# A change to a kernel

A Trainium2 kernel in raw Bass. Each change is traced through the code before it is run; then its result is given, and at the end why.

## The inputs

The reference program's inputs, by name, type and shape:

~~~text
L0_attn_x: float32 [8, 512, 128]
L0_attn_W_q: float32 [128, 128]
L0_attn_b_q: float32 [128]
L0_attn_W_k: float32 [128, 128]
L0_attn_b_k: float32 [128]
L0_attn_W_v: float32 [128, 128]
L0_attn_b_v: float32 [128]
L0_attn_W_o: float32 [128, 128]
L0_attn_b_o: float32 [128]
L0_attn_rel_k_table: float32 [5, 8]
L0_attn_rel_v_table: float32 [5, 8]
L0_ffn_Wqkv: float32 [6, 128, 3072]
L0_ffn_q_scale: float32 [6, 64]
L0_ffn_k_scale: float32 [6, 64]
L0_ffn_Wo: float32 [6, 1024, 128]
L0_ffn_ln_g: float32 [6, 128]
L0_ffn_ln_b: float32 [6, 128]
L0_ffn_W1: float32 [6, 128, 682]
L0_ffn_b1: float32 [6, 682]
L0_ffn_W2: float32 [6, 341, 128]
L0_ffn_b2: float32 [6, 128]
~~~

## The kernel

This version passes the check below. Parts that the changes do not touch are left out, as marked.

~~~python
from contextlib import ExitStack
import numpy as np
import concourse.bass as bass
from concourse import mybir
from concourse.alu_op_type import AluOpType as ALU
F32 = mybir.dt.float32
F32R = mybir.dt.float32r
BF16 = mybir.dt.bfloat16
I32 = mybir.dt.int32
ACT = mybir.ActivationFunctionType
X = mybir.AxisListType.X
P = 128
B, N, D = 8, 512, 128
TPS = N // P
H = 16
HA = D // H
HB = 64
INNER = H * HB
W = 32
NW = P // W
PAIRS = H // 2
# ... lines 22 to 27 left out
HB1 = HB + 1
# ... lines 29 to 31 left out
C_MQ = C_ROPE + 4 * TPS * HB
C_MQ0 = C_MQ + 2 * W
C_FAR = C_MQ0 + 2 * W
C_FART = C_FAR + P
C_SEL = C_FART + P
# ... lines 37 to 41 left out
def constants():
    c = np.zeros((P, NCONST), np.float32)
    c[:, C_ID:C_ID + P] = np.eye(P, dtype=np.float32)
    half = np.arange(0, HB, 2, dtype=np.float32)
    inv_freq = (np.float32(1.0) / np.float32(10000.0) ** (half / np.float32(HB))).astype(np.float32)
    t = np.arange(N, dtype=np.float32)
    freqs = (t[:, None] * inv_freq[None, :]).astype(np.float32)
    base = ((half + np.float32(0.4 * HB)) / np.float32(1.4 * HB)).astype(np.float32)
    power = ((t - N // 2) / np.float32(W // 2)).astype(np.float32)
# ... lines 51 to 57 left out
    rope = np.stack(tables).astype(np.float32).reshape(4, TPS, P, HB).transpose(2, 0, 1, 3)
    c[:, C_ROPE:C_MQ] = rope.reshape(P, -1)
    r, k2 = np.arange(P)[:, None] % W, np.arange(2 * W)[None, :]
    shut = np.where((k2 < r) | (k2 > r + W), MASKED, 0.0)
    c[:, C_MQ:C_MQ + 2 * W] = shut
    first = (np.arange(P)[:, None] % (2 * W) < W) & (k2 < W)
    c[:, C_MQ0:C_MQ0 + 2 * W] = np.where(first, MASKED, shut)
    far = np.where(np.arange(P)[None, :] >= np.arange(P)[:, None], MASKED, 0.0)
    c[:, C_FAR:C_FAR + P] = far
    row, query = np.arange(P)[:, None] % (2 * W), np.arange(P)[None, :]
    c[:, C_SEL:C_SEL + P] = np.where(query < W, query == row, query % W + W == row)
# ... lines 69 to 78 left out
def bc(ap, where, n):
    ap = ap.unsqueeze(where)
    return ap.broadcast_to([n if i == where else m for i, m in enumerate(ap.shape)])
def rsqrt_steps(eng, sem, count, y, x, half_x, tmp, steps=3):
# ... lines 83 to 113 left out
def rsqrt_beside(eng, sem, count, y, x, seeds, tmp, steps=3):
# ... lines 115 to 128 left out
for name, columns in (("w_pad", 2 * H * 4 * HA), ("w_all", 3 * D), ("wo", D), ("bias", 4 * D), ("rel", 2 * 3 * HA),
                      ("b_pad", 2 * (H // 4)), ("r_pad", 1)):
    end = max((place.stop for place in PARAMS.values()), default=0)
    PARAMS[name] = slice(end, end + columns)
NPARAMS = PARAMS["r_pad"].stop
def parameters(Wq, bq, Wk, bk, Wv, bv, Wo, bo, rel_k, rel_v):
    G = 4
# ... lines 136 to 142 left out
    rows = [np.broadcast_to(b.reshape(H // G, G, 1, HA), (H // G, G, 4, HA)).reshape(H // G, P).T for b in (bq, bk)]
    p[:, PARAMS["b_pad"]] = np.concatenate(rows, 1)
    p[:, PARAMS["r_pad"]] = np.tile(rel_k[0], P // HA)[:, None]
    return p
def relative_attention(nc, x, const, params, state, total, rank):
    with ExitStack() as ctx:
        sb = lambda n, s, d=F32: ctx.enter_context(nc.sbuf_tensor(n, s, d))
        sem = lambda n: ctx.enter_context(nc.semaphore(n))
        G = 4
# ... lines 152 to 167 left out
        par = sb("a_par", [P, NPARAMS])
        w_pad = par[:, PARAMS["w_pad"]].rearrange("p (i h r d) -> p i h r d", i=2, h=H, r=4)
        w_all, wo = par[:, PARAMS["w_all"]], par[:, PARAMS["wo"]]
        bias = par[:, PARAMS["bias"]].rearrange("p (i d) -> p i d", i=4)
        rel = par[:, PARAMS["rel"]].rearrange("p (i r d) -> p i r d", i=2, r=3)
        b_pad = par[:, PARAMS["b_pad"]].rearrange("p (i n) -> p i n", i=2)
        r_pad = par[:, PARAMS["r_pad"]]
# ... lines 175 to 224 left out
        slots, m_turns, last = {}, {}, [(0, 0)] * 3
        def has_slot(name, operations):
            k = len(slots) % 3
            fills, used = last[k]
            slots[name] = (k, fills + 1, used, used + operations)
            last[k] = (fills + 1, used + operations)
# ... lines 231 to 249 left out
        for y in range(GROUPS):
            s, p = divmod(y, NG)
            for j in range(PIECES):
                naturals_take(y + 1, j)
                has_slot(("turn", y, j), 1)
# ... lines 255 to 272 left out
        def bank(name, a=None):
# ... lines 274 to 301 left out
        def _(sp):
            for s in range(B):
                sp.dma_start(normed[:, s, :, :], x[s].rearrange("(t p) d -> p t d", p=P)).then_inc(x_in[s], 16)
                if s == 0:
                    sp.dma_start(par[:], params).then_inc(par_in, 16)
# ... lines 307 to 312 left out
        def _(pool):
# ... lines 314 to 316 left out
            def join_queries(y):
                wait_used(pool, ("proj", y, 0))
                if y >= NG:
                    wait_used(pool, ("turn", y - NG, PIECES - 1))
                pool.tensor_tensor(qT[:, y % NG, :], high[:, 0, :].bitcast(F32), lowT[:, 0, :], ALU.add).then_inc(joined, 1)
            def join_keys(y):
                wait_used(pool, ("proj", y, 1))
                for r in range(G):
                    rows = slice(32 * r, 32 * (r + 1))
                    pool.wait_ge(joined, JOINS * y + 1 + r)
                    pool.tensor_tensor(kT[rows, y % NG, r, 1:N], high[rows, 1, 0:N - 1].bitcast(F32), lowT[rows, 1, 0:N - 1],
                                       ALU.add).then_inc(joined, 1)
                pool.wait_ge(joined, JOINS * (y + 1))
            def add_bias(s):
                pool.wait_ge(xo_in, 16 * s + 16)
                pool.tensor_tensor(xo[:], xo[:], bc(bias[:, 3, :], 1, TPS), ALU.add).then_inc(xo_made, 1)
# ... lines 333 to 340 left out
            def near_values(s):
# ... lines 342 to 344 left out
                for i in range(2):
                    pool.tensor_tensor(per_tile_head(pv_near[:, i, :, :]), per_tile_head(near[:, s % 2, :, 2 + 2 * i, :]),
                                       bc(p01[:, i, :, :], 3, HA), ALU.mult).then_inc(pool_chain, 1)
# ... lines 348 to 359 left out
            for n, (i, r) in enumerate(((0, 2), (1, 2), (0, 1), (1, 1))):
                pool.tensor_tensor(per_head(near_bias[:, 1 + n, :]), per_head(bias[:, 1 + i, :]),
                                   bc(rel[:, i, r, :], 1, H), ALU.add).then_inc(bias_made, 1)
            pool.wait_ge(bias_made, 5)
            pool.tensor_tensor(per_head(far_v_bias), per_head(far_v_bias), bc(rel[:, 1, 0, :], 1, H),
# ... lines 365 to 367 left out
            pool.tensor_tensor(b_low[:], b_pad[:], bc(part[:, 0:2], 2, NG), ALU.mult).then_inc(bias_made, 1)
            pool.wait_ge(bias_made, 8)
            pool.tensor_tensor(b_low[:], b_low[:], bc(rank["const"][:, C_ONE:C_ONE + 2], 2, NG), ALU.add).then_inc(bias_made, 1)
            pool.tensor_tensor(b_pad[:], b_pad[:], bc(part[:, 2:4], 2, NG), ALU.mult).then_inc(bias_made, 1)
# ... lines 372 to 394 left out
        def _(pe):
# ... lines 396 to 401 left out
            def project(y, i):
                s, g = divmod(y, NG)
                me = ("proj", y, i)
                wait_slot(pe, me)
                if g == 0:
                    wait_m_used(pe, ("x", s))
                pe.matmul(bank(me, 0), w_pad[:, i, G * g:G * (g + 1), :, :].rearrange("p h r d -> p (h r d)"),
                          xT[:, 1:N + 1], start=True, stop=True).then_inc(filled(me), 1)
# ... lines 410 to 416 left out
            def shut(target, mask):
                pe.matmul(target, rank["id_bf"][:], bc(mask, 1, target.shape[1]) if len(target.shape) == 3 else mask,
                          start=True, stop=False, skip_group_check=True)
            def score(target, left, right):
                return pe.matmul(target, left, right, start=False, stop=True, skip_group_check=True)
# ... lines 422 to 447 left out
            def turned(y, j):
                me = ("turn", y, j)
# ... lines 450 to 469 left out
            def values(y, kt):
                s, g = divmod(y, NG)
                for j in ((0, 1), (2, 3), (4,), ())[kt]:
                    wait_used(pe, ("turn", y, j))
# ... lines 474 to 480 left out
                for r in range(G):
                    done = pe.matmul(O[32 * r:32 * (r + 1), P * kt:N], va[:, s % 2, kt, G * g + r, :], probs[:, r, at:at + n],
                                     start=(kt == 0), stop=(kt == 2), skip_group_check=True)
# ... lines 484 to 491 left out
            def turn_sums(s, i):
# ... lines 493 to 497 left out
                for g in range(NG):
                    at = 144 * (i % 2) + 36 * g
                    done = pe.matmul(bank(me, i // 2)[:, at:at + 36], sumsT[:, g, P * TILES[i]:P * (TILES[i] + 1)], keep,
                                     start=True, stop=True, skip_group_check=True)
# ... lines 502 to 517 left out
            for i in range(2):
                project(0, i)
# ... lines 520 to 522 left out
            for y in (1, 2):
                for i in range(2):
                    project(y, i)
# ... lines 526 to 530 left out
            for y in range(GROUPS):
                s, p = divmod(y, NG)
                for j in range(PIECES):
# ... lines 534 to 547 left out
                    if j == 2 and y + 3 < GROUPS:
                        project(y + 3, 0)
# ... lines 550 to 555 left out
                if y + 3 < GROUPS:
                    project(y + 3, 1)
# ... lines 558 to 567 left out
        def _(act):
# ... lines 569 to 583 left out
            def weights(y, j):
                me = ("turn", y, j)
# ... lines 586 to 634 left out
        def _(dve):
# ... lines 636 to 647 left out
            def maximum(y, j):
                me = ("nat", y, j)
                wait_filled(dve, me)
                pair = maxima[:, y % 2, 2 * (j % 2):2 * (j % 2) + 2, :]
                if j < 2:
                    target, source = pair[:, :, 4], bank(me)
                elif j < 4:
                    target, source = pair[:, :, 0:4], bank(me).rearrange("p a (t c) -> p a t c", t=TPS)
                else:
                    target, source = maxima[:, y % 2, :, 5], bank(me).rearrange("p a (h c) -> p (a h) c", h=2)
                dve.tensor_reduce(target, source, X, ALU.max).then_inc(used(me), 1)
            def near_scores(s):
                for i in range(2):
                    dve.wait_ge(prods, 2 * s + i + 1)
                    dve.tensor_reduce(s01[:, i, :, :], per_tile_head(prod[:, i, :, :]), X, ALU.add).then_inc(s01_ready, 1)
# ... lines 663 to 668 left out
            def negate_maxima(y):
                s, g = divmod(y, NG)
                heads = slice(G * g, G * (g + 1))
                for j in range(PIECES):
                    wait_used(dve, ("nat", y, j))
                dve.tensor_reduce(maxima[:, y % 2, :, 6], maxima[:, y % 2, :, 0:3], X, ALU.max).then_inc(top_ready, 1)
# ... lines 675 to 686 left out
            def less_maxima(y):
                wait_m_filled(dve, ("neg", y))
                if y >= 2:
                    wait_used(dve, ("turn", y - 2, PIECES - 1))
                dve.tensor_tensor(qm[:, y % 2, :], qT[:, y % NG, :].bitcast(F32), M[:], ALU.add).then_inc(m_used, 1)
            def normalize(s):
# ... lines 693 to 698 left out
                halves = lambda v: v.rearrange("p (a t) h -> p a (t h)", a=2)
                dve.tensor_tensor(halves(den[:]), o[:, :, :, HA], halves(p_sum[:]), ALU.add).then_inc(used(me), 1)
# ... lines 701 to 706 left out
                dve.tensor_tensor(per_tile_head(on[:]), per_tile_head(on[:]), bc(rden[:], 3, HA), ALU.mult).then_inc(fin, 1)
# ... lines 708 to 711 left out
            def norm(first, last, chained):
                for i in range(first, last):
# ... lines 714 to 716 left out
                dve.wait_ge(stats_made, last)
                for i in range(first, last):
                    dve.bn_aggr(mv[:, i, :], stats[:, i, :]).then_inc(mv_made, 1)
                dve.wait_ge(mv_made, last)
                now = slice(first, last)
# ... lines 722 to 725 left out
                for i in range(first, last):
                    dve.tensor_scalar(tiles[:, i, :], tiles[:, i, :], mv[:, i, 0:1], rstd[:, i:i + 1],
                                      ALU.subtract, ALU.mult).then_inc(norm_made, 1)
# ... lines 729 to 733 left out
            for r in range(G):
                rows = slice(32 * r, 32 * (r + 1))
                dve.tensor_copy(kT[rows, :, r, 0], rank["const"][rows, C_SHUT:C_SHUT + 1].broadcast_to([32, NG])).then_inc(filled_in, 1)
# ... lines 737 to 766 left out
def windowed_layers(nc, Wqkv, qs, ks, Wout, ln_g, ln_b, W1, b1, W2, b2, state, total, rank, out):
    with ExitStack() as ctx:
        sb = lambda n, s, d=F32: ctx.enter_context(nc.sbuf_tensor(n, s, d))
        sem = lambda n: ctx.enter_context(nc.semaphore(n))
        VALUES = 3
        w_hi, w_lo = sb("w_hi", [P, 3 * INNER], F32R), sb("w_lo", [P, 3 * INNER], F32R)
        w_out = sb("w_out", [P, PAIRS, D])
        qk_scale = sb("qk_scale", [P, 4, HB])
        rope = sb("rope", [P, 4, TPS, HB])
# ... lines 776 to 790 left out
        qT = sb("qT", [P, PAIRS, P])
        kT = sb("kT", [P, 2, PAIRS, W + P])
        va = sb("va", [P, VALUES, 2, PAIRS, HB1])
        vs = sb("vs", [P, 2, 3, PAIRS, HB1])
        m = sb("m", [P, 2, PAIRS])
        shared = sb("shared", [P, 3, INNER])
        e = shared[:, 0, :].rearrange("p (j r k) -> p j r k", j=PAIRS, r=2)
        pw = shared[:, 1, :].rearrange("p (j r k) -> p j r k", j=PAIRS, r=2)
        pT = shared[:, 2, :].rearrange("p (j q) -> p j q", j=PAIRS)
        hT = shared[:].rearrange("p a (b n) -> p (a b) n", b=2).rearrange("p (a j) n -> p a j n", a=2)
        rden = sb("rden", [P, 2, PAIRS])
        on = sb("on", [P, PAIRS, 2, HB])
        oT = sb("oT", [P, PAIRS, P])
        credit = sb("credit", [P, 48])
        zeros = sb("zeros", [P, PAIRS, W])
# ... lines 806 to 812 left out
        PS = ctx.enter_context(nc.psum_tensor("PS", [P, 8, 512], F32))
        ident = rank["const"][:, C_ID:C_ID + P]
        mask_bf, mean_w = rank["mask_bf"], rank["mean_w"]
        sel_bf = mask_bf[:, C_SEL - C_MQ:C_SEL - C_MQ + P]
        mask_q = {t: mask_bf[:, 2 * W * (t == 0):2 * W * (t == 0) + 2 * W] for t in range(TPS)}
# ... lines 818 to 822 left out
        VS_IN = 16 * 8
        THIRDS = (2, 1, 0)
        def placed(par, w):
            return ((0, None, 1, 2), (0, 1, 2, None))[par][w]
# ... lines 827 to 829 left out
        vs_in = [sem("vs_in0"), sem("vs_in1")]
        out_done = sem("out_done")
        hi_made, lo_made, rope_made = sem("hi_made"), sem("lo_made"), sem("rope_made")
        hi1_made, lo1_made = sem("hi1_made"), sem("lo1_made")
        xh_made, xl_made = sem("xh_made"), sem("xl_made")
        q_mm, k_mm, v_mm = sem("q_mm"), sem("k_mm"), sem("v_mm")
        sqq_made, sqk_made = sem("sqq_made"), sem("sqk_made")
        rq_made, rk_made = sem("rq_made"), sem("rk_made")
        ss_made = sem("ss_made")
        half_made, ln_made, seed_made, rn_more = sem("half_made"), sem("ln_made"), sem("seed_made"), sem("rn_more")
        addq_made, addk_made = sem("addq_made"), sem("addk_made")
        qn_made, kn_made = sem("qn_made"), sem("kn_made")
        carried = sem("carried")
# ... lines 843 to 849 stand in the diff
        pt_mm, pT_made = sem("pt_mm"), sem("pT_made")
        pv_begun, s_begun, carry_begun = sem("pv_begun"), sem("s_begun"), sem("carry_begun")
        pv_mm = sem("pv_mm")
        rden_made, on_made = sem("rden_made"), sem("on_made")
        ot_mm = sem("ot_mm")
        oT_made = sem("oT_made")
        y_mm = sem("y_mm")
        attn_done = sem("attn_done")
        fsf_made, mean_mm, cen_made = sem("fsf_made"), sem("mean_mm"), sem("cen_made")
        sqf_made, var_mm, f_chain, rb_mm = sem("sqf_made"), sem("var_mm"), sem("f_chain"), sem("rb_mm")
        xn_made, fh_made, fl_made = sem("xn_made"), sem("fh_made"), sem("fl_made")
        g_mm, a_mm = sem("g_mm"), sem("a_mm")
        gel_made, h_made = sem("gel_made"), sem("h_made")
# ... lines 863 to 874 left out
        def at(T, back, n, i):
            return n * (T - back + CREDIT) + i
# ... lines 877 to 879 left out
            if t == 0:
                return s, 1
            if t == 2 and not (isinstance(s, int) and s == B - 1):
                return s + 1, 0
            return None
        def half_source(s, half, rows):
            first = N // 2 * half + (1 if rows.start == 0 else 0)
            return state[rows, bass.ds(s, 1), first:first + N // 2].rearrange("p a n -> p (a n)")
        def halves(lay, s, half):
            return 2 * (lay * B + s) + half
        def half_free(eng, lay, s, half):
            eng.wait_ge(v_mm, 2 * (lay * (B * TPS) + s * TPS + 2 * half - 2 + CREDIT))
        def number(lay, s, t):
# ... lines 893 to 898 stand in the diff
            eng.wait_ge(xh_made, 2 * halves(lay, s, half) + 2)
            cols = slice(N // 2 * half, N // 2 * (half + 1))
            for n, rows in enumerate((slice(0, 64), slice(64, P))):
                if n:
                    eng.wait_ge(xl_made, 2 * halves(lay, s, half) + 1)
                eng.tensor_tensor(xl[rows, cols], half_source(s, half, rows), xh[rows, cols].bitcast(F32),
                                  ALU.subtract).then_inc(xl_made, 1)
        def third(i):
            return slice(INNER * i, INNER * (i + 1))
        def last_projected(eng, lay):
            eng.wait_ge(v_mm, 2 * (lay * (B * TPS) + CREDIT))
        def feed_forward(eng, step):
            for i in range(B // 2):
                step(i, i + 1 if i + 1 < B // 2 else None)
        @block.sync
        def _(sp):
            def load_out(lay):
                sp.dma_start(w_out[:], Wout[bass.ds(lay, 1), :, :].rearrange("a (j p) d -> p (a j) d", p=P)).then_inc(wout_in, 16)
            def load_attention(lay):
# ... lines 918 to 920 left out
                for i, v in enumerate((qs, ks)):
                    v = v[bass.ds(lay, 1), :]
                    wide = v.broadcast_to([P, HB])
# ... lines 924 to 939 left out
            def layer(lay, prefetch):
                def slot(lay, s, t, ages):
                    T = number(lay, s, t)
                    sm, tm = before(s, t)
                    if 1 in ages:
                        sp.wait_ge(v_made, at(T, 1, 2, 2))
                        sp.wait_ge(pv_mm, at(T, 3, 2, 2))
                        now, here, last = tm % 2, room(s, t, 1), room(s, t, 2)
                        for par in range(2):
                            r = 2 * W * par
                            for to, tile, row, n in [(r, last, P - W, W)] + [(r + W, here, 0, W)]:
                                sp.dma_start(vs[to:to + n, now, 0, :, :], va[row:row + n, tile, par, :, :]).then_inc(vs_in[now], 16)
                            for w in range(1, NW):
                                k = placed(par, w)
                                if k is not None:
                                    sp.dma_start(vs[r:r + 2 * W, now, k, :, :],
                                                 va[W * (w - 1):W * (w + 1), here, par, :, :]).then_inc(vs_in[now], 16)
# ... lines 957 to 960 left out
                sp.wait_ge(qt_mm, 2 * (lay * (B * TPS) + B * TPS + CREDIT))
# ... lines 962 to 977 left out
        def _(pool):
# ... lines 979 to 986 left out
            def scale_rope(lay):
                pool.wait_ge(scale_in, 96 * lay + 96)
                pool.wait_ge(rk_made, 2 * (lay * (B * TPS) + CREDIT))
                pool.wait_ge(rq_made, 2 * (lay * (B * TPS) + CREDIT))
                for i in range(4):
                    pool.tensor_tensor(rope[:, i, :, :],
                                       rank["const"][:, C_ROPE + i * TPS * HB:C_ROPE + (i + 1) * TPS * HB].rearrange("p (t d) -> p t d", t=TPS),
                                       bc(qk_scale[:, i, :], 1, TPS), ALU.mult).then_inc(rope_made, 1)
            def rope_and_scale(lay, s, t):
# ... lines 996 to 1000 left out
                def scale(i, added, done):
                    pool.wait_ge(added, at(T, 0, 1, 1))
                    h = mine[:, i, :].rearrange("p (h d) -> p h d", h=H)
                    pool.tensor_tensor(h, h, bc(rn[:, H * i:H * (i + 1)], 2, HB), ALU.mult).then_inc(done, 1)
                add(1, rk_made, addk_made)
                add(0, rq_made, addq_made)
# ... lines 1007 to 1009 left out
                scale(0, addq_made, qn_made)
                scale(1, addk_made, kn_made)
                new = next_half(s, t)
                if new is not None:
                    pool.wait_ge(kn_made, at(T, 0, 1, 1))
                    split_rest(pool, lay, *new)
                    pool.wait_ge(xl_made, 2 * halves(lay, *new) + 2)
            def layer(lay, follows):
# ... lines 1018 to 1021 left out
                def slot(lay, s, t, ages):
                    T = number(lay, s, t)
                    if 1 in ages:
                        pool.wait_ge(kT_made, at(T, 2, 2, 2))
                        pool.wait_ge(s_mm, at(T, 3, 1, 1))
                        pool.sem_inc(carry_begun, 1)
                        pool.tensor_copy(kT[:, 1 - t % 2, :, 0:W], kT[:, t % 2, :, P:P + W]).then_inc(carried, 1)
                    if list(ages) == CLOSING:
                        norm(0)
                    if 0 in ages:
                        rope_and_scale(lay, s, t)
                    if (s, t) == (2, 3):
                        pool.wait_ge(hi1_made, lay + 1)
                        pool.tensor_tensor(w1_lo[:], w1_raw[:], w1_hi[:].bitcast(F32), ALU.subtract).then_inc(lo1_made, 1)
                attention(pool, lay, slot)
                def step(old, new):
# ... lines 1038 to 1041 left out
                    if follows and old == 1:
                        last_projected(pool, lay + 1)
                        for n, i in enumerate(THIRDS):
                            pool.wait_ge(hi_made, 3 * (lay + 1) + n + 1)
                            pool.tensor_tensor(w_lo[:, third(i)], w_raw[:, third(i)], w_hi[:, third(i)].bitcast(F32),
                                               ALU.subtract).then_inc(lo_made, 1)
# ... lines 1048 to 1058 left out
        def _(pe):
            def split_matmul(out, hi, lo, w_hi, w_lo):
                pe.matmul(out, hi, w_hi, start=True, stop=False)
                pe.matmul(out, lo, w_hi, start=False, stop=False)
                return pe.matmul(out, hi, w_lo, start=False, stop=True)
            def project(i, c, bank, t, done):
                cols = slice(INNER * i + 512 * c, INNER * i + 512 * (c + 1))
                split_matmul(PS[:, bank, :], xh[:, P * t:P * (t + 1)], xl[:, P * t:P * (t + 1)],
                             w_hi[:, cols], w_lo[:, cols]).then_inc(done, 1)
            def turn(bank, source, done):
                for j in range(4):
                    last = pe.transpose(PS[:, bank, P * j:P * (j + 1)], source(j), ident)
                last.then_inc(done, 1)
            def score_pairs(t, pairs):
                for pair in pairs:
# ... lines 1074 to 1080 stand in the diff
                return last
            def mix_values(s, t, c, done):
                for pair in range(4 * c, 4 * (c + 1)):
                    for par in range(2):
                        rows = slice(2 * W * par, 2 * W * (par + 1))
                        for w in range(NW):
                            k = placed(par, w)
                            v = va[rows, room(s, t), par, pair, :] if k is None else vs[rows, t % 2, k, pair, :]
                            last = pe.matmul(PS[W * w:W * (w + 1), (0, 2)[c] + par, HB1 * (pair % 4):HB1 * (pair % 4 + 1)],
                                             pT[rows, pair, W * w:W * (w + 1)], v, start=True, stop=True,
                                             skip_group_check=True)
                last.then_inc(done, 1)
            def slot(lay, s, t, ages):
                T = number(lay, s, t)
                (s1, tile1), (s2, tile2) = before(s, t, 1), before(s, t, 2)
                project_new, score, mix = 0 in ages, 1 in ages, 2 in ages
                closing, ending = list(ages) == CLOSING, list(ages) == LAST
# ... lines 1098 to 1104 stand in the diff
                    pe.wait_ge(qn_made, at(T, 1, 1, 1))
                    if project_new:
                        pe.wait_ge(rk_made, at(T, 0, 2, c + 1))
                    turn(4 + c, lambda j: roped(0)(4 * c + j), qt_mm)
                def turn_k(c):
                    pe.wait_ge(kn_made, at(T, 1, 1, 1))
                    if mix:
                        pe.wait_ge(on_made, at(T, 2, 2, 1))
                    turn(c, lambda j: roped(1)(4 * c + j), kt_mm)
                def turn_mixed(c):
                    if score:
                        pe.wait_ge(qT_made, at(T, 1, 2, c + 1))
# ... lines 1117 to 1141 stand in the diff
                if closing:
                    pe.wait_ge(v_made, at(T, 1, 2, 2))
                    pe.wait_ge(rq_made, at(T, 1, 2, 2))
                    for a in range(2):
                        mean(lay, 0, a, 6 + a)
                if ending:
                    pe.wait_ge(ffw_in, FFW_IN * lay + FFW_IN)
# ... lines 1149 to 1171 stand in the diff
                if ending:
                    pe.wait_ge(xn_made, 2 * lay * B + 3)
                    hidden(lay, 0, 0, 1)
                if score:
                    if s == 0 and t == 1:
                        pe.wait_ge(ffn_done, lay * B + B)
                    turn_k(0)
                if mix:
                    turn_mixed(0)
                if closing:
                    for a in range(2):
                        spread(lay, 0, a, 6 + a)
                if score:
                    turn_k(1)
                if mix:
                    turn_mixed(1)
                if ending:
# ... lines 1189 to 1206 stand in the diff
                i, c, bank = OPENING[n]
                if n == 0:
                    pe.wait_ge(xl_made, 2 * halves(lay, 0, 0) + 2)
                if c == 0:
                    pe.wait_ge(lo_made, 3 * lay + {2: 1, 1: 2, 0: 3}[i])
                if n == 1:
                    pe.wait_ge(fl_made, lay * B)
                if n == 2:
                    pe.wait_ge(v_made, at(T, 0, 2, 1))
                if n in (3, 4):
                    pe.wait_ge(rk_made, at(T, 0, 2, n - 2))
                if n == 5:
                    pe.wait_ge(rq_made, at(T, 0, 2, 1))
                project(i, c, bank, 0, {2: v_mm, 1: k_mm, 0: q_mm}[i])
            def mean(lay, i, a, bank):
                pe.wait_ge(fsf_made, 2 * (lay * B + i * 2 + a) + 2)
                pe.matmul(PS[:, bank, :], mean_w[:], fsf[:, a, 0:N], start=True, stop=True).then_inc(mean_mm, 1)
            def variance(lay, i, a, bank):
                pe.wait_ge(sqf_made, lay * B + i * 2 + a + 1)
                for t in range(TPS):
                    last = pe.matmul(PS[:, bank, TPS * a + t:TPS * a + t + 1], sqf[:, a, P * t:P * (t + 1)], mean_w[:, 0:1],
                                     start=True, stop=True, skip_group_check=True)
                last.then_inc(var_mm, 1)
            def spread(lay, i, a, bank):
                pe.wait_ge(f_chain, (lay * (B // 2) + i + 1) * RN_OPS)
                for t in range(TPS):
                    last = pe.transpose(PS[:, bank, P * t:P * (t + 1)],
                                        rstd[:, TPS * a + t:TPS * a + t + 1].broadcast_to([P, P]), ident)
                last.then_inc(rb_mm, 1)
            def hidden(lay, i, a, j):
# ... lines 1237 to 1240 left out
                for k, (sem_read, done) in enumerate(((gel_made, g_mm), (h_made, a_mm))):
                    bank = 4 + (6 * a + 2 * j + k) % 4
                    pe.wait_ge(sem_read, 3 * U + j + 1)
                    cols = slice(FF * (1 - k) + o, FF * (1 - k) + o + w)
                    split_matmul(PS[0:w, bank, :], w1_hi[:, cols], w1_lo[:, cols], fh[:, a, :], fl[:, a, :]).then_inc(done, 1)
            def output(lay, i, a):
# ... lines 1247 to 1249 left out
                for j, (o, w) in enumerate(FC):
                    last = pe.matmul(PS[:, a, :], w2[0:w, j, :], hT[0:w, a, j, :], start=(j == 0), stop=(j == 2))
                last.then_inc(y2_mm, 1)
# ... lines 1253 to 1299 left out
            for s in range(B):
# ... lines 1301 to 1303 left out
                for t in range(TPS):
                    last = pe.transpose(PS[:, 2 + s % 4, P * t:P * (t + 1)], state[:, s, 1 + P * t:1 + P * (t + 1)], ident)
                last.then_inc(out_mm, 1)
        @block.scalar
        def _(act):
# ... lines 1309 to 1315 left out
            def split_half(lay, s, half):
                half_free(act, lay, s, half)
                act.wait_ge(ffn_done, lay * B + s + 1)
                act.wait_ge(xl_made, 2 * halves(lay, s, half))
                cols = slice(N // 2 * half, N // 2 * (half + 1))
                for rows in (slice(0, 64), slice(64, P)):
                    copy(xh[rows, cols], half_source(s, half, rows)).then_inc(xh_made, 1)
# ... lines 1323 to 1331 left out
            def square(T, i, c, bank, projected, done):
                act.wait_ge(projected, at(T, 0, 2, c + 1))
                act.wait_ge(ss_made, at(T, 1, 2, i + 1))
                act.activation(sq[:, i, 512 * c:512 * (c + 1)], PS[:, bank, :], ACT.Square).then_inc(done, 1)
            def values(lay, s, t, c, bank):
                T = number(lay, s, t)
                act.wait_ge(pv_mm, at(T, 3, 2, 2))
                if s * TPS + t >= 2:
                    act.wait_ge(vs_in[t % 2], VS_IN * (lay * (B * 2) + s * 2 + t // 2))
                act.wait_ge(v_mm, at(T, 0, 2, c + 1))
                copy(va[:, room(s, t), :, 4 * c:4 * (c + 1), 0:HB],
                     PS[:, bank, :].rearrange("p (j r d) -> p r j d", j=4, r=2)).then_inc(v_made, 1)
            def opening(lay, n):
                i, c, bank = OPENING[n]
                if i == 2:
                    values(lay, 0, 0, c, bank)
                else:
                    square(number(lay, 0, 0), i, c, bank, (q_mm, k_mm)[i], (sqq_made, sqk_made)[i])
            def slot(lay, s, t, ages):
                T = number(lay, s, t)
                p = t % 2
                def weigh(c):
                    act.wait_ge(pt_mm, at(T, 3, 2, c + 1))
                    act.wait_ge(e_made, at(T, 2, 2, c + 1))
                    act.activation(pw[:, 4 * c:4 * (c + 1), :, :], e[:, 4 * c:4 * (c + 1), :, :], ACT.Exp).then_inc(pw_made, 1)
                ending = list(ages) == LAST
                def pairs(buffer, c, bank, done):
                    copy(buffer[:, 4 * c:4 * (c + 1), :], PS[:, bank, :].rearrange("p (j q) -> p j q", j=4)).then_inc(done, 1)
                def turned_weights(c):
                    act.wait_ge(pv_mm, at(T, 3, 2, c + 1))
                    act.wait_ge(pt_mm, at(T, 2, 2, c + 1))
                    pairs(pT, c, 2 + c, pT_made)
                def turned_k(c):
                    act.wait_ge(s_mm, at(T, 3, 1, 1))
                    act.wait_ge(carried, at(T, 2, 1, 1))
                    act.wait_ge(kt_mm, at(T, 1, 2, c + 1))
                    copy(kT[:, 1 - p, 4 * c:4 * (c + 1), W:],
                         PS[:, c, :].rearrange("p (j q) -> p j q", j=4)).then_inc(kT_made, 1)
                def turned_q(c):
# ... lines 1371 to 1388 stand in the diff
                    turned_weights(1)
                if 0 in ages:
                    square(T, 0, 1, 7, q_mm, sqq_made)
                if 1 in ages:
                    turned_q(0)
                    turned_q(1)
                if 0 in ages:
                    values(lay, s, t, 1, 6)
                if 1 in ages:
                    turned_k(0)
                if 2 in ages:
                    act.wait_ge(y_mm, at(T, 3, 1, 1))
                    if ending:
                        gate(lay, 0, 0, 0)
                    for c in range(2):
                        if c and 1 in ages:
                            turned_k(1)
                        act.wait_ge(ot_mm, at(T, 2, 2, c + 1))
                        pairs(oT, c, (0 if ending else 4) + c, oT_made)
# ... lines 1408 to 1410 left out
                elif 1 in ages:
                    turned_k(1)
                if 0 in ages:
# ... lines 1414 to 1423 left out
            def gate(lay, i, a, j):
# ... lines 1425 to 1428 left out
                act.activation(gel[0:w, (3 * a + j) % 2, :], PS[0:w, 4 + (6 * a + 2 * j) % 4, :], ACT.Gelu,
# ... lines 1430 to 1467 left out
        def _(dve):
            def center(lay, i, a, bank):
# ... lines 1470 to 1472 left out
                dve.tensor_tensor(cen[:, a, :], fsf[:, a, 0:N], PS[:, bank, :], ALU.subtract).then_inc(cen_made, 1)
            def deviations(lay, i, bank):
                V = lay * (B // 2) + i
                dve.wait_ge(var_mm, lay * B + i * 2 + 2)
                dve.tensor_scalar(var[:], PS[:, bank, 0:2 * TPS], 1e-5, None, ALU.add).then_inc(f_chain, 1)
                dve.wait_ge(f_chain, V * RN_OPS + 1)
                rsqrt_beside(dve, f_chain, V * RN_OPS + 1, rstd[:], var[:], seeds[:], f_tmp[:])
            def norm(lay, i, a, bank):
# ... lines 1481 to 1483 left out
                dve.tensor_tensor(cen[:, a, :], cen[:, a, :], PS[:, bank, :], ALU.mult).then_inc(xn_made, 1)
# ... lines 1485 to 1489 left out
                dve.tensor_tensor(fl[:, a, :], cen[:, a, :], fh[:, a, :].bitcast(F32), ALU.subtract).then_inc(fl_made, 1)
            def swapped(a):
                return bass.AP(a.tensor, a.offset + 32, [list(a.ap[0]), [64, 8], [-32, 2], [1, 32]])
            def rope_half(T, t, i, c, bank, squared, turned, added, done):
                dve.wait_ge(squared, at(T, 0, 2, c + 1))
                dve.wait_ge(turned, at(T, 2, 2, 2))
                dve.wait_ge(added, at(T, 1, 1, 1))
                src = PS[:, bank, :].rearrange("p (h d) -> p h d", h=8)
                cols = slice(512 * c, 512 * (c + 1))
                o1 = t1[:, t % 2, i, cols].rearrange("p (h d) -> p h d", h=8)
                o2 = t2[:, i, cols].rearrange("p (h d) -> p h d", h=8)
                dve.tensor_tensor(o1, src, bc(rope[:, 2 * i, t, :], 1, 8), ALU.mult)
                dve.tensor_tensor(o2.rearrange("p h (a d) -> p h a d", a=2), swapped(PS[:, bank, :]),
                                  bc(rope[:, 2 * i + 1, t, :].rearrange("p (a d) -> p a d", a=2), 1, 8),
                                  ALU.mult).then_inc(done, 1)
            def square_sum(T, i, squared):
                dve.wait_ge(squared, at(T, 0, 2, 2))
                dve.tensor_reduce(ss[:, H * i:H * (i + 1)], sq[:, i, :].rearrange("p (h d) -> p h d", h=H),
                                  X, ALU.add).then_inc(ss_made, 1)
# ... lines 1509 to 1512 left out
            def opening(lay, n):
                T = number(lay, 0, 0)
                i, c, bank = OPENING[n]
                if n == 1:
                    dve.wait_ge(rope_made, 4 * lay + 4)
                    dve.wait_ge(lo_made, 3 * lay + 3)
                if i == 1:
                    rope_half(T, 0, 1, c, bank, sqk_made, kt_mm, addk_made, rk_made)
                if i == 0:
                    rope_half(T, 0, 0, c, bank, sqq_made, qt_mm, addq_made, rq_made)
            def lengths(T):
                square_sum(T, 0, sqq_made)
                square_sum(T, 1, sqk_made)
                half_squares(T)
            def slot(lay, s, t, ages):
# ... lines 1528 to 1544 stand in the diff
                        center(lay, 0, a, 6 + a)
                if ending:
                    norm(lay, 0, 1, 7)
                if 0 in ages:
                    rope_half(T, t, 1, 0, 4, sqk_made, kt_mm, addk_made, rk_made)
                    rope_half(T, t, 1, 1, 5, sqk_made, kt_mm, addk_made, rk_made)
# ... lines 1551 to 1556 stand in the diff
                        dve.wait_ge(ot_mm, at(T, 3, 2, c + 1))
                        bank = (0, 2)[c]
                        o = PS[:, bank:bank + 2, 0:4 * HB1].rearrange("p r (j e) -> p r j e", e=HB1)
                        js = slice(4 * c, 4 * (c + 1))
                        dve.reciprocal(rden[:, :, js], o[:, :, :, HB]).then_inc(rden_made, 1)
                        dve.wait_ge(rden_made, 2 * (T - 2) + c + 1)
# ... lines 1563 to 1572 stand in the diff
                if 2 in ages:
                    dve.wait_ge(y_mm, at(T, 2, 1, 1))
                    dve.wait_ge(ffn_done, lay * B + s2 + 1)
                    now = state[:, bass.ds(s2, 1), 1 + P * tile2:1 + P * (tile2 + 1)]
                    dve.tensor_tensor(now, PS[:, 2 if ending else 4, 0:P].unsqueeze(1), now, ALU.add).then_inc(attn_done, 1)
                if ending:
                    hidden(lay, 0, 0, 2)
            def hidden(lay, i, a, j):
                U = lay * B + i * 2 + a
                o, w = FC[j]
                dve.wait_ge(a_mm, 3 * U + j + 1)
                dve.wait_ge(gel_made, 3 * U + j + 3)
                dve.scalar_tensor_tensor(hT[0:w, a, j, :], PS[0:w, 4 + (6 * a + 2 * j + 1) % 4, :],
                                         b1c[0:w, 0, j:j + 1], gel[0:w, (3 * a + j) % 2, :],
                                         ALU.add, ALU.mult).then_inc(h_made, 1)
            def feed(lay, follows):
# ... lines 1589 to 1591 left out
                def finish(i, a):
# ... lines 1593 to 1597 left out
                    dve.scalar_tensor_tensor(now, PS[:, a, :], b2c[:, 0:1], now, ALU.add, ALU.add).then_inc(ffn_done, 1)
# ... lines 1599 to 1634 left out
            tile_counts = ((v_mm, 2), (pv_mm, 2), (attn_done, 1), (oT_made, 2), (on_made, 2), (y_mm, 1), (ot_mm, 2),
                           (qt_mm, 2), (kt_mm, 2), (k_mm, 2), (q_mm, 2), (sqq_made, 2), (sqk_made, 2), (rq_made, 2),
                           (rk_made, 2), (addq_made, 1), (addk_made, 1), (ss_made, 2), (qn_made, 1), (kn_made, 1),
                           (carried, 1), (qT_made, 2), (kT_made, 2), (v_made, 2), (s_mm, 1), (e_made, 2), (pw_made, 2),
                           (pt_mm, 2), (pT_made, 2))
# ... lines 1640 to 1643 left out
            for n, i in enumerate(THIRDS):
                dve.wait_ge(hi_made, n + 1)
                dve.tensor_tensor(w_lo[:, third(i)], w_raw[:, third(i)], w_hi[:, third(i)].bitcast(F32),
                                  ALU.subtract).then_inc(lo_made, 1)
# ... lines 1648 to 1655 left out
            for s in range(B):
                dve.wait_ge(out_mm, s + 1)
                dve.tensor_tensor(total[:, s, :, :], PS[:, 2 + s % 4, :].rearrange("p (t d) -> p t d", t=TPS),
# ... lines 1659 to 1685 left out
~~~

## The check

Each version is built for the chip and then run in the instruction-level simulator with its race detector on. The run must end, and the outputs must be finite and agree with the reference within bounds. A version can fail by a data race, a semaphore race, a deadlock, NaN or inf, wrong values, a read of memory that it has not written, or a refusal by the build. The simulator fills memory that was never written with NaN and refuses most reads of bytes that still belong to an earlier tile.

## Change 1, to the kernel above

~~~diff
--- before.py
+++ after.py
@@ -843,7 +843,7 @@
         qt_mm, kt_mm = sem("qt_mm"), sem("kt_mm")
         qT_made, kT_made = sem("qT_made"), sem("kT_made")
         v_made = sem("v_made")
-        s_mm = sem("s_mm")
+        s0_mm, s_mm = sem("s0_mm"), sem("s_mm")
         m_made = sem("m_made")
         e_made = sem("e_made")
         pw_made = sem("pw_made")
@@ -893,6 +893,8 @@
             return lay * (B * TPS) + s * TPS + t
         def before(s, t, n=1):
             return (s, t - n) if t >= n else (s - 1, t - n + TPS)
+        def after(s, t):
+            return (s, t + 1) if t + 1 < TPS else (s + 1, 0)
         def split_rest(eng, lay, s, half):
             half_free(eng, lay, s, half)
             eng.wait_ge(ffn_done, lay * B + s + 1)
@@ -1074,7 +1076,7 @@
                     for w in range(NW):
                         for par in range(2):
                             rows = slice(HB * par, HB * (par + 1))
-                            last = pe.matmul(PS[W * w:W * (w + 1), 2 + par, 2 * W * pair:2 * W * (pair + 1)],
+                            last = pe.matmul(PS[W * w:W * (w + 1), (2, 0)[pair // 4] + par, 2 * W * (pair % 4):2 * W * (pair % 4 + 1)],
                                              qT[rows, pair, W * w:W * (w + 1)],
                                              kT[rows, t % 2, pair, W * w:W * (w + 2)],
                                              start=False, stop=True, skip_group_check=True)
@@ -1098,7 +1100,6 @@
                 oT_at, y_at = (0, 2) if ending else (4, 4)
                 roped = lambda i: lambda j: t1[:, tile1 % 2, i, P * j:P * (j + 1)]
                 def turn_weights(c):
-                    pe.wait_ge(e_made, at(T, 2, 2, 2))
                     pe.wait_ge(pw_made, at(T, 2, 2, c + 1))
                     turn(2 + c, lambda j: pw[:, 4 * c + j, :, :].rearrange("p r k -> p (r k)"), pt_mm)
                 def turn_q(c):
@@ -1117,25 +1118,31 @@
                     pe.wait_ge(on_made, at(T, 2, 2, c + 1))
                     turn(oT_at + c, lambda j: on[:, 4 * c + j, :, :].rearrange("p r d -> p (r d)"), ot_mm)
                 def mix_half(c):
+                    if c == 0:
+                        pe.wait_ge(e_made, at(T, 2, 2, 2))
                     pe.wait_ge(pT_made, at(T, 2, 2, c + 1))
                     pe.sem_inc(pv_begun, 1)
                     mix_values(s2, tile2, c, pv_mm)
+                def mask_half(c):
+                    for par in range(2):
+                        rows = slice(HB * par, HB * (par + 1))
+                        pe.matmul(PS[:, (2, 0)[c] + par, 0:8 * W], sel_bf[rows, :], bc(mask_q[tile1][rows, :], 1, 4),
+                                  start=True, stop=False, skip_group_check=True)
                 def score_half(c):
                     pe.wait_ge(carried, at(T, 1, 1, 1))
                     pe.wait_ge(qT_made, at(T, 1, 2, c + 1))
                     pe.wait_ge(kT_made, at(T, 1, 2, c + 1))
                     pe.sem_inc(s_begun, 1)
                     return score_pairs(tile1, range(4 * c, 4 * (c + 1)))
-                if project_new:
-                    if t % 2 == 0:
-                        pe.wait_ge(xl_made, 2 * halves(lay, s, t // 2) + 2)
+                if (s, t) == (0, 1):
                     pe.wait_ge(rq_made, at(T, 1, 2, 2))
                     project(2, 0, 7, t, v_mm)
-                    if s == 0 and t == 1:
-                        pe.wait_ge(rk_made, at(T, 1, 2, 2))
+                    pe.wait_ge(rk_made, at(T, 1, 2, 2))
                 pe.wait_ge(attn_done, at(T, 3, 1, 1))
                 if project_new:
                     project(1, 0, 4, t, k_mm)
+                    if mix:
+                        turn_weights(0)
                     project(1, 1, 5, t, k_mm)
                     pe.wait_ge(v_made, at(T, 1, 2, 2))
                     project(0, 0, 6, t, q_mm)
@@ -1149,23 +1156,25 @@
                     pe.wait_ge(hi1_made, lay + 1)
                     pe.wait_ge(lo1_made, lay + 1)
                     hidden(lay, 0, 0, 0)
+                if mix and not project_new:
+                    turn_weights(0)
+                    turn_weights(1)
                 if mix:
-                    turn_weights(0)
+                    pe.wait_ge(vs_in[tile2 % 2], VS_IN * (lay * (B * 2) + s2 * 2 + tile2 // 2) + VS_IN)
+                    mix_half(0)
+                if mix and project_new:
+                    turn_weights(1)
                 if project_new:
                     pe.wait_ge(v_made, at(T, 0, 2, 1))
                     project(0, 1, 7, t, q_mm)
-                if mix:
-                    turn_weights(1)
-                    pe.wait_ge(vs_in[tile2 % 2], VS_IN * (lay * (B * 2) + s2 * 2 + tile2 // 2) + VS_IN)
-                    mix_half(0)
                 if score:
                     turn_q(0)
                     turn_q(1)
+                if mix:
+                    mix_half(1)
                 if project_new:
                     pe.wait_ge(rq_made, at(T, 0, 2, 1))
                     project(2, 1, 6, t, v_mm)
-                if mix:
-                    mix_half(1)
                 if closing:
                     for a in range(2):
                         variance(lay, 0, a, 6)
@@ -1189,18 +1198,23 @@
                     hidden(lay, 0, 0, 2)
                 if score:
                     pe.wait_ge(on_made, at(T, 2, 2, 2))
-                    for par in range(2):
-                        rows = slice(HB * par, HB * (par + 1))
-                        pe.matmul(PS[:, 2 + par, :], sel_bf[rows, :], bc(mask_q[tile1][rows, :], 1, PAIRS),
-                                  start=True, stop=False, skip_group_check=True)
-                    score_half(0)
+                    mask_half(0)
+                    score_half(0).then_inc(s0_mm, 1)
                 if mix:
                     pe.wait_ge(oT_made, at(T, 2, 2, 2))
                     for pair in range(PAIRS):
                         last = pe.matmul(PS[:, y_at, 0:P], w_out[:, pair, :], oT[:, pair, :],
                                          start=(pair == 0), stop=(pair == PAIRS - 1))
                     last.then_inc(y_mm, 1)
+                if project_new and (s, t) != (B - 1, TPS - 1):
+                    s_next, t_next = after(s, t)
+                    if t_next % 2 == 0:
+                        pe.wait_ge(xl_made, 2 * halves(lay, s_next, t_next // 2) + 2)
+                    pe.wait_ge(rq_made, at(T, 0, 2, 2))
+                    project(2, 0, 7, t_next, v_mm)
                 if score:
+                    pe.wait_ge(kT_made, at(T, 1, 2, 2))
+                    mask_half(1)
                     score_half(1).then_inc(s_mm, 1)
             def opening(lay, n):
                 T = number(lay, 0, 0)
@@ -1371,18 +1385,19 @@
                     act.wait_ge(s_mm, at(T, 2, 1, 1))
                     act.wait_ge(qt_mm, at(T, 1, 2, c + 1))
                     pairs(qT, c, 4 + c, qT_made)
+                if 2 in ages:
+                    weigh(0)
                 if ending:
                     shift(lay, 1)
                 if 0 in ages:
                     values(lay, s, t, 0, 7)
                     square(T, 1, 0, 4, k_mm, sqk_made)
                 if 2 in ages:
-                    weigh(0)
+                    turned_weights(0)
                 if 0 in ages:
                     square(T, 1, 1, 5, k_mm, sqk_made)
                 if 2 in ages:
                     weigh(1)
-                    turned_weights(0)
                 if 0 in ages:
                     square(T, 0, 0, 6, q_mm, sqq_made)
                 if 2 in ages:
@@ -1528,17 +1543,17 @@
                 T = number(lay, s, t)
                 s2, tile2 = before(s, t, 2)
                 closing, ending = list(ages) == CLOSING, list(ages) == LAST
+                def less_maximum(tile, c):
+                    js = slice(4 * c, 4 * (c + 1))
+                    scores = PS[:, (2, 0)[c]:(4, 2)[c], 0:8 * W].rearrange("p r (j k) -> p r j k", j=4)
+                    dve.tensor_reduce(m[:, :, js], scores, X, ALU.max).then_inc(m_made, 1)
+                    dve.wait_ge(m_made, 2 * tile + c + 1)
+                    dve.wait_ge(pw_made, at(tile, 1, 2, c + 1))
+                    dve.tensor_tensor(e[:, js, :, :].rearrange("p j r k -> p r j k"), scores,
+                                      bc(m[:, :, js], 3, 2 * W), ALU.subtract).then_inc(e_made, 1)
                 if 2 in ages:
                     dve.wait_ge(s_mm, at(T, 2, 1, 1))
-                    dve.tensor_reduce(m[:].rearrange("p r j -> p (r j)"),
-                                      PS[:, 2:4, :].rearrange("p r (j k) -> p (r j) k", j=PAIRS), X, ALU.max).then_inc(m_made, 1)
-                    dve.wait_ge(m_made, T - 1)
-                    for c in range(2):
-                        js = slice(4 * c, 4 * (c + 1))
-                        dve.wait_ge(pw_made, at(T, 3, 2, c + 1))
-                        dve.tensor_tensor(e[:, js, :, :].rearrange("p j r k -> p r j k"),
-                                          PS[:, 2:4, 256 * c:256 * (c + 1)].rearrange("p r (j k) -> p r j k", j=4),
-                                          bc(m[:, :, js], 3, 2 * W), ALU.subtract).then_inc(e_made, 1)
+                    less_maximum(T - 2, 1)
                 if closing:
                     dve.wait_ge(addq_made, at(T, 1, 1, 1))
                     for a in range(2):
@@ -1551,6 +1566,8 @@
                     rope_half(T, t, 0, 0, 6, sqq_made, qt_mm, addq_made, rq_made)
                 if 2 in ages:
                     for c in range(2):
+                        if 0 in ages and c:
+                            rope_half(T, t, 0, 1, 7, sqq_made, qt_mm, addq_made, rq_made)
                         if closing and c:
                             deviations(lay, 0, 6)
                         dve.wait_ge(pv_mm, at(T, 2, 2, c + 1))
@@ -1563,10 +1580,14 @@
                         dve.tensor_tensor(on[:, js, :, :].rearrange("p j r d -> p r j d"), o[:, :, :, 0:HB],
                                           bc(rden[:, :, js], 3, HB), ALU.mult).then_inc(on_made, 1)
                 if 0 in ages:
-                    rope_half(T, t, 0, 1, 7, sqq_made, qt_mm, addq_made, rq_made)
+                    if 2 not in ages:
+                        rope_half(T, t, 0, 1, 7, sqq_made, qt_mm, addq_made, rq_made)
                     lengths(T)
                 if closing:
                     norm(lay, 0, 0, 6)
+                if 1 in ages:
+                    dve.wait_ge(s0_mm, T)
+                    less_maximum(T - 1, 0)
                 if ending:
                     for j in range(2):
                         hidden(lay, 0, 0, j)
~~~

### Trace

1. Hunks in order.
 - `s0_mm` is a new semaphore; `after` is a new helper.
 - `score_pairs`: pairs 0-3 go to banks 2,3 and pairs 4-7 to banks 0,1, columns 0-255.
 - `turn_weights` loses its `e_made` wait; `mix_half(0)` gains it.
 - `mask_half(c)` masks two banks, 256 columns each.
 - `project(2, 0, 7, ...)` moves to the end of the previous slot, with its `xl_made` and `rq_made` waits.
 - PE order for weights, mixing and projections changes; score half 1 is last.
 - ACT: `weigh(0)` and `turned_weights(0)` come earlier.
 - DVE: `less_maximum(tile, c)`, half 0 at the end of the scoring slot and half 1 at the start of the next; the second query rope moves between the two PV halves.

2. Shapes. `8 * W` is 256. The mask operand is [64, 4, 64], 256 columns for `PS[:, bank, 0:256]`. Pair 7 lands at `2 * W * 3`, columns 192-255 of bank 0 or 1. DVE reads `PS[:, 2:4, 0:256]` for c=0 and `PS[:, 0:2, 0:256]` for c=1, as [P, 2, 4, 64], reduced to `m[:, :, js]`, [P, 2, 4]. Only one PSUM tensor enters each DVE instruction. Every column read was written by a mask matmul.

3. Accumulation. Each mask uses `start=True`, clearing its bank over all four quadrants; scores follow with `start=False` on the same bank. Does anything with `start=True` hit banks 2,3 between mask 0 and its scores? `mask_half(0)` is directly followed by `score_half(0)`, and likewise for half 1. Row tile `par` always writes bank base+`par`, so two row tiles never share a bank here.

4. Counts. `m_made` carries no credit. Tile 0 half 0 (slot T=1) waits for 1, half 1 (slot T=2) for 2; tile 1 for 3 and 4; tile 31 for 63 (slot 32) and 64 (slot 33). `s0_mm` in slot T covers tiles 0..T-1, so T is right: 1 at T=1, 32 in the closing slot. The next layer continues at tile 32, whose scoring is in slot 33 of that numbering, giving 33. `e_made` still gets two per tile in order c=0, c=1.

5. V projection trips. Slot (0,1) issues `project(2, 0, 7, 1)` itself, then at its end the one for t=2. Slot (0,2) issues none first and t=3 at its end; (0,3) issues (1,0). Slot (7,2) issues (7,3), and (7,3) is excluded. Each tile gets exactly one c=0, and `v_mm` order stays V(T,0), V(T,1), V(T+1,0). `half_free` for (s+1, 0) needs 2*(4s+2+CREDIT), reached only by V(4s+1,1), the last reader of half 0. The early V(T+1,0) cannot meet an even count before its turn.

6. Are `xh` and `xl` ready early enough, or is there a cycle? At the end of slot (s,3) PE waits for `2 * halves(lay, s + 1, 0) + 2`. The pool makes it in slot (s,2), after `kn_made` of that tile, needing `v_mm` up to tile 4s+1. At the end of (0,1), half (0,1) comes from pool slot (0,0). Neither depends on PE work behind the wait. The ACT call of `split_half` is in left-out lines; no printed ACT wait in slot T depends on the PE's tail of slot T. If `s` is a runtime value, the tuple comparison depends on left-out loop code; nothing printed shows trouble.

7. PE banks, full slot T.
 - Bank 4: `attn_done` T-3 guards the y it held; bank 5 by `oT_made`, waited before y.
 - `turn_weights(0)` writes bank 2, holding score half 0 of T-2. `pw_made` (T-2,1) follows ACT's wait on `e_made` (T-2,1), the last DVE read of banks 2 and 3. That covers bank 3 for `turn_weights(1)` too, so the removed wait is not missed there.
 - Bank 6: `v_made` (T-1,2), then q half 0.
 - `mix_half(0)` writes banks 0,1, holding score half 1: `e_made` (T-2,2) now stands before it.
 - Bank 7: `v_made` (T,1) before `project(0, 1, 7, t, q_mm)`.
 - `mix_half(1)` writes banks 2,3 after `pT_made` (T-2,2), whose copy follows the first on ACT.

8. Second half of the slot. `turn_q` waits `rk_made` (T,c+1) for banks 4,5. `turn_k(0)` waits `on_made` (T-2,1), clearing banks 0,1. `mask_half(0)` waits `on_made` (T-2,2), clearing 2,3. V(T+1,0) into bank 7 waits `rq_made` (T,2). `mask_half(1)` waits `kT_made` (T-1,2), so ACT is finished with banks 0 and 1. DVE's reads of banks 2,3 in `less_maximum(T-1, 0)` run beside PE work in banks 4, 7, 0, 1; the next write to bank 2 needs `pw_made` (T-1,1).

9. Deadlock through the engines, T=10.
 - ACT: `weigh(0)` needs `e_made` (8,1), from DVE at the end of slot 9, after `s0_mm` 9; and `pt_mm` (7,1), slot 9.
 - PE: k half 0, weights 0, k half 1, q half 0; `mix_half(0)` needs `pT_made` (8,1), which ACT gives after `square` k 0, with k half 0 already issued.
 - ACT `weigh(1)` needs `e_made` (8,2): DVE's first work of slot 10, after `s_mm` of tile 8, the end of PE slot 9.
 - DVE's q rope half 1 needs `q_mm` (10,2), issued before `mix_half(1)`; PE waits on the second `on_made` only later.
 - DVE's last wait, `s0_mm` 10, precedes y on PE and needs `pw_made` (8,1), already given. No cycle.

10. Ends of the layer. Slot (0,1) has no mix, so rope half 1 runs under `2 not in ages`. Closing: `turn_weights(0)` and `(1)` run back to back; ACT copies weights 0, then weighs 1, and PE does not wait for that copy in between. `norm(lay, 0, 0, 6)` stands before the new half-0 maximum and needs `spread`, issued before the scores. Last: DVE does half 1 of tile 31; y in bank 2 and oT in banks 0,1 follow both `on_made` counts. Where ACT runs `shift(lay, 0)` is left out.

11. Aliased storage: `hT` overlaps `e`, `pw`, `pT`. Does e of tile 0, now written in slot (0,1), hit the preceding layer's `hT`? PE waits `ffn_done, lay * B + B` before `turn_k(0)` there, ahead of `s0_mm`. In LAST, `hidden` on DVE waits `gel_made`, from gates after both weighs. For `m`, half 0 is rewritten after `s0_mm`, behind PE's `pw_made` wait, hence behind the old subtraction. Half 1 is behind `s_mm`, whose PE slot waited on the earlier `e_made`. The `e` halves wait on `pw_made` of tile-1.

12. `qT` is rewritten after `s_mm` (T-2), which still marks both halves; `kT` and the carry use T-3. No printed line waits on `s_begun` or `pv_begun`, and their increments per tile are unchanged.

13. Weighing. No fault stands on the printed lines. The riskiest new access is PV half 0 over score half 1 in banks 0,1, closed by `pe.wait_ge(e_made, at(T, 2, 2, 2))` in `mix_half`. Next is the early V projection in bank 7, closed by `pe.wait_ge(rq_made, at(T, 0, 2, 2))`. The remaining risk lies in left-out ACT ordering around closing and in the slot loop. The forecast is a pass.

Verdict before the run: it passes the check (chance of passing: 84 in 100).

### Result

The version passed the check.

## Why change 1 passed

A near version failed with a data race:

~~~text
PsumBankConflict: PSUM bank conflict (core 0): PE WRITE(PS) and the earlier DVE READ(PS) both use PSUM bank 2, partitions 0-31, and nothing orders them: the earlier instruction is DVE instruction #684 and engine PE is only synchronized with DVE instructions through #680.
Prior Instruction I-30634 : DVE TensorReduce wait:S[s0_mm]>=R[DVE_tmp_30631] out=[dt.float32@m_set:[[16, 128], [8, 2], [1, 4]]] in=[dt.float32@PS_set+1024:[[4096, 128], [512, 2], [64, 4], [1, 64]]] op=AluOpType.max axis=AxisListType.X  update:S[m_made]++1
[cut]
~~~

From that version to this one (the hunks that bear on the fault; 2 others are left out):

~~~diff
--- before.py
+++ after.py
@@ -1077,5 +1077,5 @@
                         for par in range(2):
                             rows = slice(HB * par, HB * (par + 1))
-                            last = pe.matmul(PS[W * w:W * (w + 1), 2 + par, 2 * W * pair:2 * W * (pair + 1)],
+                            last = pe.matmul(PS[W * w:W * (w + 1), (2, 0)[pair // 4] + par, 2 * W * (pair % 4):2 * W * (pair % 4 + 1)],
                                              qT[rows, pair, W * w:W * (w + 1)],
                                              kT[rows, t % 2, pair, W * w:W * (w + 2)],
@@ -1121,7 +1119,14 @@
                     turn(oT_at + c, lambda j: on[:, 4 * c + j, :, :].rearrange("p r d -> p (r d)"), ot_mm)
                 def mix_half(c):
+                    if c == 0:
+                        pe.wait_ge(e_made, at(T, 2, 2, 2))
                     pe.wait_ge(pT_made, at(T, 2, 2, c + 1))
                     pe.sem_inc(pv_begun, 1)
                     mix_values(s2, tile2, c, pv_mm)
+                def mask_half(c):
+                    for par in range(2):
+                        rows = slice(HB * par, HB * (par + 1))
+                        pe.matmul(PS[:, (2, 0)[c] + par, 0:8 * W], sel_bf[rows, :], bc(mask_q[tile1][rows, :], 1, 4),
+                                  start=True, stop=False, skip_group_check=True)
                 def score_half(c):
                     pe.wait_ge(carried, at(T, 1, 1, 1))
@@ -1194,8 +1199,5 @@
                 if score:
                     pe.wait_ge(on_made, at(T, 2, 2, 2))
-                    for par in range(2):
-                        rows = slice(HB * par, HB * (par + 1))
-                        pe.matmul(PS[:, 2 + par, :], sel_bf[rows, :], bc(mask_q[tile1][rows, :], 1, PAIRS),
-                                  start=True, stop=False, skip_group_check=True)
+                    mask_half(0)
                     score_half(0).then_inc(s0_mm, 1)
                 if mix:
@@ -1212,4 +1214,6 @@
                     project(2, 0, 7, t_next, v_mm)
                 if score:
+                    pe.wait_ge(kT_made, at(T, 1, 2, 2))
+                    mask_half(1)
                     score_half(1).then_inc(s_mm, 1)
             def opening(lay, n):
@@ -1542,5 +1546,5 @@
                 def less_maximum(tile, c):
                     js = slice(4 * c, 4 * (c + 1))
-                    scores = PS[:, 2:4, 256 * c:256 * (c + 1)].rearrange("p r (j k) -> p r j k", j=4)
+                    scores = PS[:, (2, 0)[c]:(4, 2)[c], 0:8 * W].rearrange("p r (j k) -> p r j k", j=4)
                     dve.tensor_reduce(m[:, :, js], scores, X, ALU.max).then_inc(m_made, 1)
                     dve.wait_ge(m_made, 2 * tile + c + 1)
~~~

The change lets DVE start `less_maximum(T - 1, 0)` on `s0_mm`, before PE has run `score_half(1)` of the same tile. Nothing orders that score half after the DVE read.

The change is safe because the two never share a bank. `score_pairs` picks `(2, 0)[pair // 4] + par`, so pairs 4 to 7 and `mask_half(1)` go to banks 0 and 1, while `PS[:, (2, 0)[c]:(4, 2)[c], 0:8 * W]` reads banks 2 and 3 for c=0. The next PE write to bank 2 is `turn_weights(0)` in the next slot, behind `pw_made`, which follows `e_made`.

The near version kept both halves in banks 2 and 3, split by columns. Its message names a DVE TensorReduce waiting on `s0_mm`, input offset 1024 elements, which is bank 2, against a PE write in bank 2, partitions 0-31. The PE instruction is not printed; likely it is the first matmul of `score_half(1)`, w=0, par=0.

The deciding rule is in the message and on the Trainium skill's PSUM page: two engines may not use one bank and quadrant at once, even at disjoint columns. The kernel before the change also had one bank pair, but DVE read it only after `s_mm`, once both halves were finished. Neither version has been run on a chip here.

The trace in hindsight. Step 8 decided it: it put the DVE reads of banks 2 and 3 beside PE work in other banks and named the `pw_made` wait before bank 2 is written again.

Step 10 has two false statements. "PE does not wait for that copy in between": `turn_weights(1)` waits for the second `pw_made`, which comes from `weigh(1)`, queued on ACT after `turned_weights(0)`. "oT in banks 0,1 follow both `on_made` counts": `turn_mixed(0)`, writing bank 0, waits for the first count only. That suffices, since banks 0 and 1 held mixed half 0.

Step 9 has one false statement, "DVE's last wait, `s0_mm` 10": after `less_maximum(T - 1, 0)` DVE still waits at `dve.wait_ge(y_mm, at(T, 2, 1, 1))`. This makes no cycle, since PE issues `score_half(0)` before the y matmuls, and these wait on `oT_made`, not on the new maximum.

Steps 6 and 10 left doubts on unseen lines: the slot loop, and where ACT runs `shift(lay, 0)`. The pass settles both for the simulator only.

To carry over. When a reader is released after half of a PSUM result while the matmul engine continues with the other half, check that the halves lie in different banks or quadrants, not only in different columns, and find the wait before the first half's banks are written again.
